# A change to a kernel

A Trainium2 kernel in raw Bass. Each change is traced through the code before it is run; then its result is given, and at the end why.

## The inputs

From the reference program:

~~~python
kernel_name = 'mk_decoder_postln_d2_seqx_r4_8726a9'
~~~

The reference program's inputs, by name, type and shape:

~~~text
x: float32 [4, 512, 256]
ctx_768: float32 [4, 64, 192]
mask_BxS2_bk0: bool [4, 64]
mask_BxS_bf1: bool [4, 512]
mask_BxS2_bf1: bool [4, 64]
L0_attn_W_qkv: float32 [256, 768]
L0_attn_b_qkv: float32 [768]
L0_attn_W_out: float32 [256, 256]
L0_attn_b_out: float32 [256]
L0_xattn_ln_x_g: float32 [192]
L0_xattn_ln_x_b: float32 [192]
L0_xattn_ln_l_g: float32 [256]
L0_xattn_ln_l_b: float32 [256]
L0_xattn_qn_g: float32 [64]
L0_xattn_kn_g: float32 [64]
L0_xattn_Wq: float32 [256, 256]
L0_xattn_Wkv: float32 [512, 192]
L0_xattn_Wlkv: float32 [512, 256]
L0_xattn_Wo: float32 [256, 256]
L0_xattn_bo: float32 [256]
L0_ffn_Wr: float32 [256, 8]
L0_ffn_W1: float32 [8, 256, 1024]
L0_ffn_W2: float32 [8, 1024, 256]
L1_attn_Wq: float32 [256, 1024]
L1_attn_Wk: float32 [256, 1024]
L1_attn_Wv: float32 [256, 1024]
L1_attn_pre_proj: float32 [16, 16]
L1_attn_post_proj: float32 [16, 16]
L1_attn_mem_k: float32 [16, 16, 64]
L1_attn_mem_v: float32 [16, 16, 64]
L1_attn_Wo: float32 [1024, 256]
L1_attn_bo: float32 [256]
L1_xattn_Wq: float32 [256, 128]
L1_xattn_Wk: float32 [192, 128]
L1_xattn_Wv: float32 [192, 256]
L1_xattn_W_film_in: float32 [256, 512]
L1_xattn_b_film_in: float32 [512]
L1_xattn_W_film_out: float32 [256, 512]
L1_xattn_b_film_out: float32 [512]
L1_xattn_g_norm_in: float32 [256]
L1_xattn_b_norm_in: float32 [256]
L1_xattn_g_norm_out: float32 [256]
L1_xattn_b_norm_out: float32 [256]
L1_xattn_g_ffn: float32 [256]
L1_xattn_b_ffn: float32 [256]
L1_xattn_W1: float32 [256, 1024]
L1_xattn_b1: float32 [1024]
L1_xattn_W2: float32 [1024, 256]
L1_xattn_b2: float32 [256]
L1_xattn_log_dt: float32 [256]
L1_xattn_A_re: float32 [256, 64]
L1_xattn_A_im: float32 [256, 64]
L1_xattn_C_re: float32 [256, 64]
L1_xattn_C_im: float32 [256, 64]
L1_xattn_D_skip: float32 [256]
L1_xattn_mod_gate: float32 []
L1_ffn_router_w: float32 [256, 64]
L1_ffn_router_b: float32 [64]
L1_ffn_w1: float32 [64, 256, 64]
L1_ffn_b1: float32 [64, 64]
L1_ffn_w2: float32 [64, 64, 256]
L1_ffn_b2: float32 [64, 256]
L1_ffn_sw1: float32 [2, 256, 512]
L1_ffn_sb1: float32 [2, 512]
L1_ffn_sw2: float32 [2, 512, 256]
L1_ffn_sb2: float32 [2, 256]
~~~

## The kernel

This version passes the check below. Parts that the changes do not touch are left out, as marked.

~~~python
from contextlib import ExitStack
import numpy as np
import concourse.bass as bass
from concourse import mybir
F32 = mybir.dt.float32
I32 = mybir.dt.int32
U8 = mybir.dt.uint8
ACT = mybir.ActivationFunctionType
ALU = mybir.AluOpType
AX = mybir.AxisListType
P = 128
B, S, D = 4, 512, 256
# ... lines 13 to 177 left out
        py = [ps(f"py{i}", [P, D]) for i in range(2)]
# ... lines 179 to 568 left out
        pC, py = misc[0:C, 0:2 * P].rearrange("p (a q) -> p a q", a=2), misc[:, D:2 * D]
# ... lines 570 to 909 left out
        before = sb("before", [P, P])
# ... lines 911 to 1073 left out
        py = [ps(f"py{i}", [P, D]) for i in range(2)]
# ... lines 1075 to 1169 left out
                        act.activation(h[j % 2][:, half * 512:half * 512 + 512], ph[half][:], ACT.Relu).then_inc(h_done, 1)
                def result(j):
                    act.wait_ge(y_full, j + 1)
                    if j >= 3:
                        act.wait_ge(y_stored[j % 3], 16 * (j // 3))
                    act.copy(ys[:, j % 3, :], py[j % 2][:]).then_inc(y_done, 1)
                rows(0)
                rows(1)
                relu(0)
                for j in range(SLOTS):
                    if j + 1 < SLOTS:
                        relu(j + 1)
                    result(j)
                    if j + 2 < SLOTS:
                        rows(j + 2)
                    c, k = j // K.PIECES, j % K.PIECES
                    if c < CHUNKS and k == 1:
                        K.growth(act, c)
                    if c < CHUNKS and k == 2:
                        K.waves(act, c)
            @block.vector
            def _(dve):
                for j in range(SLOTS):
                    if j >= 2:
                        dve.wait_ge(y_full, j - 1)
                    for half in range(2):
                        dve.wait_ge(h_turned, 2 * j + half + 1)
                        dve.tensor_copy(hT[j % 2][:, half * HF:half * HF + HF, :], pT[half][:]).then_inc(hT_ready, 1)
                    if j // K.PIECES < CHUNKS:
                        K.piece(dve, j // K.PIECES, j % K.PIECES)
H1, DH1 = 16, 64
INNER1 = H1 * DH1
MEM = 16
TOP1 = 64
R8 = P // H1
NR = P // R8
HIDE = -1e30
GONE = -3e38
ORDER = (0, 3, 1, 2)
KEYS1 = MEM + S
KK1 = INNER1 // P
CH1 = KEYS1 // P + 1
STEPS1 = NR // 2
GROUPS1 = B * NT
PAIRS1 = GROUPS1 * STEPS1
def l1_group(n):
    return n // NT, ORDER[n % NT]
def l1_tile(g):
    n, r = g // NR, g % NR
    i = ORDER[n % NT]
    return n, i, r, MEM + i * P + R8 * (r + 1)
def l1_units(k):
    b, pos, s = k // (NT * STEPS1), k // STEPS1 % NT, k % STEPS1
    if k == -1:
        return [("q", 0, m) for m in range(KK1)] + [("k", 0, m) for m in range(KK1)] + [("s", 0, j) for j in range(8)]
    if k < 0 or k >= PAIRS1:
        return []
    if pos == 0:
        return [("s", 1, 2 * s + a) for a in range(2)] if b == 0 and s < 4 else []
    if pos == 1:
        if s < 2:
            return [("v", b, 5 * s + m) for m in range(5)]
        j = (s - 2) % 3
        return [("s", NT * b + 2 + (s - 2) // 3, x) for x in ((0, 1, 2), (3, 4, 5), (6, 7))[j]]
    if b + 1 == B:
        return []
    if pos == 2:
        return ([("q", b + 1, 2 * s + a) for a in range(2)] if s < 4 else
                [("k", b + 1, 2 * (s - 6) + a) for a in range(2)] if s >= 6 else [])
    if s < 2:
        return [("k", b + 1, 2 * (s + 2) + a) for a in range(2)]
    if s < 4:
        return [("s", NT * (b + 1), 4 * (s - 2) + a) for a in range(4)]
    return [("s", NT * (b + 1) + 1, 2 * (s - 4) + a) for a in range(2)]
def l1_fills(unit):
    kind, n, j = unit
    return 1 if kind != "s" else 4 if l1_group(n)[1] == NT - 1 else 2
def l1_heads(k):
    n = k // STEPS1 - 1
    s = k % STEPS1
# ... lines 1250 to 1259 stand in the diff
        return [n]
    if n >= 1 and s == 0 and (n - 1) % NT != 0 and n - 1 < GROUPS1 - 1:
        return [n - 1]
    return []
def l1_attention(nc, G):
    with ExitStack() as ctx:
        sb, ps, sem = buffers(nc, ctx, "a1")
        wo = sb("wo", [P, KK1, D])
        w = sb("w", [P, KD, INNER1])
        xv = sb("xv", [P, KD, P])
        ones = sb("ones", [1, P])
        bo = sb("bo", [1, D])
        mv = sb("mv", [MEM, INNER1])
        cut = sb("cut", [P, R8])
        kpre = sb("kpre", [P, P])
        kpost = sb("kpost", [P, P])
        kp = sb("kp", [P, 4, P])
        kT = sb("kT", [P, KK1, KEYS1])
        qT = G.branch[:].rearrange("p t d -> p (t d)").rearrange("p (m s) -> p m s", m=KK1)
        v = sb("v", [P, CH1, INNER1])
        aT_small = sb("aT_small", [P, 2, H1, P])
        aT_large = sb("aT_large", [P, NT, H1, P])
        edge = sb("edge", [P, 2, H1, 2 * R8])
        stage = sb("stage", [P, 2, 2 * KEYS1])
        rows = sb("rows", [P, 4, KEYS1])
        mixed = sb("mixed", [P, 4, KEYS1])
        rest = sb("rest", [P, 2, KEYS1])
        least = sb("least", [P, 2])
        probs = sb("probs", [P, 4, CH1 * P])
        best = sb("best", [P, 2, TOP1 // 8, 8])
        negmax = sb("negmax", [P, 4])
        den = sb("den", [P, 4])
        rden = sb("rden", [P, 4])
        cT = sb("cT", [P, KK1, P])
        wk0 = aT_large[:].rearrange("p c h q -> p (c h q)")[:, 0:KD * INNER1].rearrange("p (k n) -> p k n", k=KD)
        psc = [ps(f"psc{i}", [P, 512]) for i in range(2)]
        pmix = ps("pmix", [P, 2, 512])
        pat = ps("pat", [P, 8, P])
        pO = [ps(f"pO{i}", [P, 512]) for i in range(2)]
        loaded, mk_loaded, w_loaded, wk_loaded = sem("loaded"), sem("mk_loaded"), sem("w_loaded"), sem("wk_loaded")
        kron, padded, v_padded = sem("kron"), sem("padded"), sem("v_padded")
        sc_full, sc_read, stage_out = sem("sc_full"), sem("sc_read"), [sem(f"stage_out{i}") for i in range(2)]
        rows_in = [sem(f"rows_in{i}") for i in range(4)]
        mix_full, mixed_ready, cut_done, top_ready = sem("mix_full"), sem("mixed_ready"), sem("cut_done"), sem("top_ready")
        neg_ready, sums_ready, kp_ready = sem("neg_ready"), sem("sums_ready"), sem("kp_ready")
        zeroed, post_full, aT_ready, o_full, o_read = (
            sem("zeroed"), sem("post_full"), sem("aT_ready"), sem("o_full"), sem("o_read"))
        dve_steps, found, compared, masked, inverted = (
            sem("dve_steps"), sem("found"), sem("compared"), sem("masked"), sem("inverted"))
        d = G.dram
        scale = DH1 ** -0.5
        BANK = 512
        HALF = KEYS1 // 2
        NG = 2 * PAIRS1
        LAST = TOP1 // 8 - 1
        def cuts(n):
            return [(0, n, 0)] if n <= BANK else [(0, HALF, 0), (HALF, n, 1)]
        def mix_banks(g):
            return {0, 1} if l1_tile(g)[3] > BANK else {g % 2}
        def chunks(g):
            return -(-l1_tile(g)[3] // P)
        def post_banks(g):
            return {0, 1} if chunks(g) > 4 else {g % 2}
        def before(g, banks):
            return max((x + 1 for x in range(max(g - 3, 0), g) if banks(x) & banks(g)), default=0)
        def searched(g):
            return l1_tile(g)[3] > TOP1
        def turned_over(g):
            return TOP1 < l1_tile(g)[3] <= TOP1 + 6 * R8
        def searches(g):
            return sum(searched(x) for x in range(g))
        def group_of_aT(n):
            return aT_small if ORDER[n % NT] < 2 else aT_large
        first_fill, first_unit = {}, {}
        fills, units = 0, 0
        for k in range(-1, PAIRS1):
            for u in l1_units(k):
                first_fill[u] = fills
                fills += l1_fills(u)
                if u[0] == "s":
# ... lines 1340 to 1345 left out
        with nc.Block() as block:
            @block.sync
            def _(sp):
                def weights(name, to, signal):
                    sp.dma_start(to, d[f"L1_attn_{name}"].rearrange("(k p) n -> p k n", p=P)).then_inc(signal, 16)
# ... lines 1351 to 1368 left out
                weights("Wq", w[:], w_loaded)
                weights("Wk", wk0, wk_loaded)
# ... lines 1371 to 1386 left out
                weights("Wv", w[:], w_loaded)
                for k in range(-3, PAIRS1):
# ... lines 1389 to 1394 left out
                    b, pos, s = k // (NT * STEPS1), k // STEPS1 % NT, k % STEPS1
                    if k >= 0 and b + 1 < B:
                        if (pos, s) == (1, 3):
                            sp.wait_ge(sc_full, fills_to(("v", b, 9)))
                            weights("Wq", w[:], w_loaded)
                        if (pos, s) == (2, 4):
                            sp.wait_ge(sc_full, fills_to(("q", b + 1, KK1 - 1)))
                            weights("Wk", w[:], w_loaded)
                        if (pos, s) == (3, 2):
                            sp.wait_ge(sc_full, fills_to(("k", b + 1, KK1 - 1)))
                            weights("Wv", w[:], w_loaded)
            LOADS = 16 * (1 + 2 * R8 + 3)
            @block.tensor
            def _(pe):
# ... lines 1409 to 1435 left out
                    for k in range(KD):
                        at = b * S + c * P - MEM
                        x = xv[:, k, :] if c == 0 else G.xT[:, k, at:at + rows_]
                        ins = pe.matmul(out[0:rows_, :], x, w[:, k, half], start=(k == 0), stop=(c > 0 and k == KD - 1))
                    if c == 0:
                        ins = pe.matmul(out[:], G.ident[0:MEM, :], mv[:, half], start=False, stop=True)
                    full(ins)
                def scores(n, j):
                    b, i = l1_group(n)
                    wd = MEM + (i + 1) * P
                    for a in range(2):
                        r = slice(64 * a, 64 * a + 64)
                        for lo, hi in ((0, wd),) if wd <= BANK else ((0, HALF), (HALF, wd)):
                            out = bank()
                            full(pe.matmul(out[:, 0:hi - lo], qT[r, j, i * P:(i + 1) * P], kT[r, j, lo:hi],
                                           start=True, stop=True))
                def mix(g):
                    wd = l1_tile(g)[3]
                    pe.wait_ge(rows_in[g % 4], 16 * (g // 4 + 1))
                    if before(g, mix_banks):
                        pe.wait_ge(mixed_ready, before(g, mix_banks))
                    for lo, hi, piece in cuts(wd):
                        at = piece if wd > BANK else g % 2
                        ins = pe.matmul(pmix[:, at, 0:hi - lo], kpre[:], rows[:, g % 4, lo:hi], start=True, stop=True)
                    ins.then_inc(mix_full, 1)
                def post(g):
                    pe.wait_ge(kp_ready, g + 1)
                    if before(g, post_banks):
                        pe.wait_ge(aT_ready, before(g, post_banks))
                    at = 0 if chunks(g) > 4 else 4 * (g % 2)
                    for c in range(chunks(g)):
                        ins = pe.matmul(pat[:, at + c, :], probs[:, g % 4, c * P:(c + 1) * P], kp[:, g % 4, :],
                                        start=True, stop=True)
                    ins.then_inc(post_full, 1)
                def heads(n, j):
                    b, i = l1_group(n)
                    if j % 4 == 0:
                        pe.wait_ge(aT_ready, NR * (n + 1))
                        pe.wait_ge(sc_read, fills_to(("v", b, 9)))
                        if n_out[0] >= 2:
                            pe.wait_ge(o_read, n_out[0] - 1)
                    out, aT = pO[n_out[0] % 2], group_of_aT(n)
                    at = (j % 4) * P
                    for c in range(i + 1):
                        for a in range(2):
                            h = 2 * j + a
                            pe.matmul(out[64 * a:64 * a + 64, at:at + P], v[:, c, h * DH1:(h + 1) * DH1], aT[:, c, h, :],
                                      start=(c == 0), stop=False)
                    for a in range(2):
                        h = 2 * j + a
                        ins = pe.matmul(out[64 * a:64 * a + 64, at + P - 2 * R8:at + P], v[:, i + 1, h * DH1:(h + 1) * DH1],
                                        edge[:, n % 2, h, :], start=False, stop=True)
                    if j % 4 == 3:
                        ins.then_inc(o_full, 1)
                        n_out[0] += 1
                def output(n):
                    b, i = l1_group(n)
                    pe.wait_ge(o_read, n_out[0])
                    out = pO[n_out[0] % 2]
                    for m in range(KK1):
                        pe.matmul(out[:, 0:D], cT[:, m, :], wo[:, m, :], start=(m == 0), stop=False)
                    pe.matmul(out[:, 0:D], ones[:], bo[:], start=False, stop=False)
                    pe.matmul(out[:, 0:D], G.ident[:], G.x[:, b * NT + i, :], start=False, stop=True).then_inc(o_full, 1)
                    n_out[0] += 1
                def side(k):
                    for kind, x, j in l1_units(k):
                        if kind == "s":
                            scores(x, j)
                        elif kind == "v":
                            values(x, j)
                        else:
                            project(kind, x, j)
                def products(k):
                    for n in l1_outs(k):
                        output(n)
                    for n, j in l1_heads(k):
                        heads(n, j)
                pe.wait_ge(mk_loaded, 32)
                side(-1)
                pe.wait_ge(loaded, LOADS)
# ... lines 1516 to 1522 stand in the diff
                        if k + 2 < PAIRS1:
                            mix(2 * (k + 2) + a)
# ... lines 1525 to 1532 stand in the diff
            @block.scalar
            def _(act):
                n_fill, n_out = [0], [0]
                def empty(to, columns):
                    act.wait_ge(sc_full, n_fill[0] + 1)
                    act.copy(to, psc[n_fill[0] % 2][columns]).then_inc(sc_read, 1)
                    n_fill[0] += 1
                def scores(u):
                    _, n, j = u
                    b, i = l1_group(n)
                    wd = MEM + (i + 1) * P
                    x = first_unit[u]
                    if x >= 2:
                        act.wait_ge(stage_out[x % 2], 16 * (x // 2))
                    for a in range(2):
                        for lo, hi in ((0, wd),) if wd <= BANK else ((0, HALF), (HALF, wd)):
                            empty(stage[:, x % 2, a * wd + lo:a * wd + hi], (slice(0, P), slice(0, hi - lo)))
                def values(b, m):
                    c, half = m // 2, slice(m % 2 * 512, m % 2 * 512 + 512)
                    n = NT * b - 1
                    if m == 0 and n >= 0:
                        act.wait_ge(o_full, 3 * n + 2)
                    if m == 0 and n < 0:
                        act.wait_ge(padded, 4)
                    rows_ = P if c < NT else MEM
                    empty(v[0:rows_, c, half], (slice(0, rows_), slice(0, 512)))
                def mixed_out(g):
                    wd = l1_tile(g)[3]
                    act.wait_ge(mix_full, g + 1)
                    if g >= 4 and searched(g - 4):
                        act.wait_ge(masked, searches(g - 3))
                    elif g >= 4:
                        act.wait_ge(sums_ready, g - 3)
                    for lo, hi, piece in cuts(wd):
                        at = piece if wd > BANK else g % 2
                        ins = act.activation(mixed[:, g % 4, lo:hi], pmix[:, at, 0:hi - lo], ACT.Copy,
                                             scale=-1.0 if turned_over(g) else 1.0)
                    ins.then_inc(mixed_ready, 1)
                def negated(g):
                    act.wait_ge(top_ready, g + 1)
                    top, sign = (least[:, g % 2:g % 2 + 1], 1.0) if turned_over(g) else (best[:, g % 2, 0, 0:1], -1.0)
                    act.activation(negmax[:, g % 4:g % 4 + 1], top, ACT.Identity, scale=sign * scale).then_inc(neg_ready, 1)
                def exps(g):
                    n, i, r, wd = l1_tile(g)
                    x = mixed[:, g % 4, 0:wd]
                    if searched(g):
                        act.wait_ge(masked, searches(g + 1))
                        x = probs[:, g % 4, 0:wd]
                    if g >= 4:
                        act.wait_ge(post_full, g - 3)
                    act.wait_ge(zeroed, 4 * n + min(r + 1, 4))
                    act.wait_ge(neg_ready, g + 1)
                    act.activation(probs[:, g % 4, 0:wd], x, ACT.Exp, bias=negmax[:, g % 4:g % 4 + 1],
                                   scale=-scale if turned_over(g) else scale,
                                   accum_out=den[:, g % 4:g % 4 + 1]).then_inc(sums_ready, 1)
                def post_out(g):
                    n, i, r, wd = l1_tile(g)
                    act.wait_ge(post_full, g + 1)
                    if r == 0 and n >= 2:
                        act.wait_ge(o_full, 3 * (n - 2) + 2)
                    at = 0 if chunks(g) > 4 else 4 * (g % 2)
                    q = slice(R8 * r, R8 * r + R8)
                    ins = act.copy(group_of_aT(n)[:, 0:i + 1, :, q],
                                   pat[:, at:at + i + 1, :].rearrange("p c (q h) -> p c h q", h=H1))
                    if chunks(g) > i + 1:
                        e = R8 * (r - NR + 2)
                        ins = act.copy(edge[:, n % 2, :, e:e + R8],
                                       pat[:, at + i + 1, :].rearrange("p (q h) -> p h q", h=H1))
                    ins.then_inc(aT_ready, 1)
                def heads(j):
                    if j % 4 == 3:
                        act.wait_ge(o_full, n_out[0] + 1)
                        act.copy(cT[:, j - 3:j + 1, :].rearrange("p m q -> p (m q)"), pO[n_out[0] % 2][:]
                                 ).then_inc(o_read, 1)
                        n_out[0] += 1
                def output(n):
                    b, i = l1_group(n)
                    act.wait_ge(o_full, n_out[0] + 1)
                    act.copy(G.x[:, b * NT + i, :], pO[n_out[0] % 2][:, 0:D]).then_inc(o_read, 1)
                    n_out[0] += 1
                def side(k):
                    for u in l1_units(k):
                        kind, x, j = u
                        if kind == "s":
                            scores(u)
                        elif kind == "v":
                            values(x, j)
                        else:
                            to = qT[:, j, :] if kind == "q" else kT[:, j, MEM:]
                            empty(to, (slice(0, P), slice(0, 512)))
                def products(k):
                    for n in l1_outs(k):
                        output(n)
# ... lines 1626 to 1634 stand in the diff
                            mixed_out(2 * (k + 1) + a)
                        if 0 <= k < PAIRS1:
                            negated(2 * k + a)
# ... lines 1638 to 1645 stand in the diff
            @block.gpsimd
            def _(pool):
                pool.memset(kpre[:], 0.0).then_inc(padded, 1)
                pool.memset(kpost[:], 0.0).then_inc(padded, 1)
                pool.memset(xv[:], 0.0).then_inc(padded, 1)
                pool.memset(v[:, NT, :], 0.0).then_inc(padded, 1)
                pool.memset(ones[:], 1.0).then_inc(kron, 1)
                pool.wait_ge(padded, 4)
                pool.wait_ge(loaded, LOADS)
                def weights(k):
                    for a in range(2):
                        g = 2 * k + a
                        pool.wait_ge(inverted, k + 1)
                        if g >= 4:
                            pool.wait_ge(post_full, g - 3)
                        pool.tensor_scalar(kp[:, g % 4, :], kpost[:], rden[:, g % 4:g % 4 + 1], None, ALU.mult
                                           ).then_inc(kp_ready, 1)
                for k in range(-1, PAIRS1):
                    n, s = k // STEPS1, k % STEPS1
                    if k >= 0 and n % NT == 0 and s == 2:
                        b = n // NT
                        if b >= 1:
                            pool.wait_ge(sc_full, fills_to(("v", b - 1, 1)))
                        pool.tensor_copy(xv[:, :, MEM:P], G.xT[:, :, b * S:b * S + P - MEM]).then_inc(v_padded, 1)
                    for a in range(2):
                        g = 2 * (k + 1) + a
                        if g < NG:
                            pool.wait_ge(mixed_ready, g + 1)
                            wd = l1_tile(g)[3]
# ... lines 1675 to 1688 stand in the diff
                            wd = l1_tile(g)[3]
                            p, x = probs[:, g % 4, 0:wd], mixed[:, g % 4, 0:wd]
                            if g >= 4:
                                pool.wait_ge(post_full, g - 3)
                            pool.wait_ge(zeroed, 4 * n + min(2 * s + a + 1, 4))
                            pool.wait_ge(found, searches(g + 1))
                            if turned_over(g):
                                ins = pool.tensor_scalar(p, x, best[:, a, LAST, 0:1], -HIDE, ALU.is_gt, ALU.mult)
                            else:
                                ins = pool.tensor_scalar(p, x, best[:, a, LAST, 7:8], HIDE, ALU.is_lt, ALU.mult)
                            ins.then_inc(compared, 1)
                    for a in range(2):
                        g = 2 * k + a
                        if k >= 0 and searched(g):
                            wd = l1_tile(g)[3]
# ... lines 1704 to 1709 stand in the diff
                count = [0]
                def signal(ins):
                    count[0] += 1
                    ins.then_inc(dve_steps, 1)
                    return count[0]
                def after(step):
                    dve.wait_ge(dve_steps, step)
                def invert(k):
                    x = slice(2 * k % 4, 2 * k % 4 + 2)
                    dve.wait_ge(sums_ready, 2 * k + 2)
                    if k >= 2:
                        dve.wait_ge(kp_ready, 2 * (k - 1))
                    dve.reciprocal(rden[:, x], den[:, x]).then_inc(inverted, 1)
                for pair in range(PAIRS1):
                    lanes = [(a, 2 * pair + a, l1_tile(2 * pair + a)[3]) for a in range(2)]
                    last = [0, 0]
                    rows_of = [mixed[:, g % 4, 0:wd] for _, g, wd in lanes]
                    over = turned_over(2 * pair)
                    rounds = [(wd - TOP1) // R8 if over else LAST for _, _, wd in lanes]
                    for a, g, wd in lanes:
                        dve.wait_ge(cut_done, g + 1)
                        if g >= 2:
                            dve.wait_ge(neg_ready, g - 1)
                        if over:
                            dve.tensor_reduce(least[:, a:a + 1], rows_of[a], AX.X, ALU.min).then_inc(top_ready, 1)
                            last[a] = signal(dve.max(best[:, a, 0, :], rows_of[a]))
# ... lines 1736 to 1743 stand in the diff
                            if q > rounds[a]:
                                continue
                            if q == 1 and not over:
                                dve.wait_ge(top_ready, g + 1)
                            else:
                                after(last[a])
                            last[a] = signal(dve.match_replace(
                                rest[:, a, 0:wd], best[:, a, q - 1, :], rows_of[a] if q == 1 else rest[:, a, 0:wd],
                                GONE))
                        for a, g, wd in lanes:
                            if q > rounds[a]:
                                continue
                            after(last[a])
                            if q < rounds[a]:
                                last[a] = signal(dve.max(best[:, a, q, :], rest[:, a, 0:wd]))
                            else:
# ... lines 1760 to 1767 stand in the diff
FR = 512
FT = FR // P
def s4d_spectrum(nc, G, kf):
    with ExitStack() as ctx:
        sb, ps, sem = buffers(nc, ctx, "ss")
        kl = sb("kl", [P, NT, D])
        dft = sb("dft", [P, NT, 2 * FR])
        pf = [ps(f"pf{i}", [P, 512]) for i in range(2)]
        loaded, spectrum, stored = sem("loaded"), sem("spectrum"), sem("stored")
        with nc.Block() as block:
            @block.sync
            def _(sp):
                sp.dma_start(kl[:], G.s4d_positions.rearrange("p (j d) -> p j d", j=NT)).then_inc(loaded, 16)
                sp.dma_start(dft[:], G.dram["c_dft"].rearrange("(k p) f -> p k f", p=P)).then_inc(loaded, 16)
            @block.scalar
            def _(act):
                for n in range(2 * FT):
                    act.wait_ge(spectrum, n + 1)
                    act.copy(kf[:, n, :], pf[n % 2][:, 0:D]).then_inc(stored, 1)
            @block.tensor
            def _(pe):
                pe.wait_ge(loaded, 32)
                for m in range(2 * FT):
                    if m >= 2:
                        pe.wait_ge(stored, m - 1)
                    for k in range(NT):
                        ins = pe.matmul(pf[m % 2][:, 0:D], dft[:, k, m * P:(m + 1) * P], kl[:, k, :],
                                        start=(k == 0), stop=(k == NT - 1))
                    ins.then_inc(spectrum, 1)
def modulation_attention(nc, G, cT):
    with ExitStack() as ctx:
        sb, ps, sem = buffers(nc, ctx, "ma")
        wq = sb("wq", [P, KD, HV * DV])
        wk = sb("wk", [PC, 2, HV * DV])
        wv = sb("wv", [PC, 2, D])
        vmask = sb("vmask", [1, B * C], U8)
        tmask = sb("tmask", [P, TT], U8)
        keep = sb("keep", [P, TT])
        hide = sb("hide", [1, B, HV, C])
        ones = sb("ones", [1, P])
        qT = sb("qT", [P, B * S])
        kd = sb("kd", [P, B, HV, C])
        v = sb("v", [C, B, D])
        sc = sb("sc", [P, 2, HV, C])
        rest = sb("rest", [P, 2, HV, C])
        best = sb("best", [P, TOPV // 8, HV, 8])
        e = sb("e", [P, 2, HV, C])
        den = sb("den", [P, HV])
        mean = sb("mean", [P, 2, C])
        mT = sb("mT", [C, B * S])
        pp = [ps(f"pp{i}", [P, 512]) for i in range(2)]
        psc = [ps(f"psc{i}", [P, 512]) for i in range(2)]
        pt = [ps(f"pt{i}", [P, 512]) for i in range(2)]
        loaded, hidden, cleared = sem("loaded"), sem("hidden"), sem("cleared")
        full, emptied, kfull, kready = sem("full"), sem("emptied"), sem("kfull"), sem("kready")
        scored, shifted, exped, meaned, turned, stored = (
            sem("scored"), sem("shifted"), sem("exped"), sem("meaned"), sem("turned"), sem("stored"))
        dve_steps, mixed, cstored = sem("dve_steps"), sem("mixed"), sem("cstored")
        d = G.dram
        scale = DV ** -0.5
        with nc.Block() as block:
            @block.sync
            def _(sp):
                sp.dma_start(wq[:], d["L1_xattn_Wq"].rearrange("(k p) n -> p k n", p=P)).then_inc(loaded, 16)
                sp.dma_start(wk[:], d["L1_xattn_Wk"].rearrange("(k p) n -> p k n", p=PC)).then_inc(loaded, 16)
                sp.dma_start(wv[:], d["L1_xattn_Wv"].rearrange("(k p) n -> p k n", p=PC)).then_inc(loaded, 16)
                sp.dma_start(vmask[:], d["mask_BxS2_bf1"].rearrange("(a b) c -> a (b c)", a=1)).then_inc(loaded, 16)
                with nc.allow_non_contiguous_dma(reason="2048 bytes of a mask onto partitions"):
                    for b in range(B):
                        sp.dma_start(tmask[:, b * NT:(b + 1) * NT],
                                     d["mask_BxS_bf1"][b].rearrange("(t p) -> p t", p=P)).then_inc(loaded, 16)
            @block.tensor
            def _(pe):
                pe.wait_ge(loaded, 128)
                for n in range(B):
                    if n >= 2:
                        pe.wait_ge(emptied, n - 1)
                    for k in range(KD):
                        ins = pe.matmul(pp[n % 2][:], wq[:, k, :], G.xT[:, k, n * S:(n + 1) * S],
                                        start=(k == 0), stop=(k == KD - 1))
# ... lines 1848 to 2029 left out
def convolve(nc, G, cT, kf):
    with ExitStack() as ctx:
# ... lines 2032 to 2046 left out
        py = [ps(f"py{i}", [P, 512]) for i in range(2)]
# ... lines 2048 to 2053 left out
        def pair(p, j):
            return G.branch[:, :, :].rearrange("p (b j) d -> p b j d", b=B)[:, 2 * p:2 * p + 2, j, :]
        with nc.Block() as block:
# ... lines 2057 to 2065 left out
            def _(pe):
                pe.wait_ge(loaded, 96)
                pe.wait_ge(one, 1)
                for p in range(2):
                    for m in range(FT):
# ... lines 2071 to 2073 left out
                        for c in range(2):
                            for k in range(NT):
                                f = (c * FT + m) * P
                                ins = pe.matmul(pf[n % 2][:, c, :], dft[:, k, f:f + P], pair(p, k),
# ... lines 2078 to 2094 left out
            def _(pool):
                pool.wait_ge(loaded, 96)
                for p in range(2):
# ... lines 2098 to 2105 left out
                    for j in range(NT):
# ... lines 2107 to 2109 left out
                        pool.tensor_tensor(sk[:, n % 2], pair(p, j), skip[:].unsqueeze(1).to_broadcast([P, 2, D]),
# ... lines 2111 to 2160 left out
        py = [ps(f"py{i}", [P, 512]) for i in range(4)]
# ... lines 2162 to 2280 left out
        py = [ps(f"py{i}", [P, 512]) for i in range(2)]
# ... lines 2282 to 2374 left out
        py = [ps(f"py{i}", [P, 512]) for i in range(NT)]
# ... lines 2376 to 2561 left out
~~~

## The check

Each version is built for the chip and then run in the instruction-level simulator with its race detector on. The run must end, and the outputs must be finite and agree with the reference within bounds. A version can fail by a data race, a semaphore race, a deadlock, NaN or inf, wrong values, a read of memory that it has not written, or a refusal by the build. The simulator fills memory that was never written with NaN and refuses most reads of bytes that still belong to an earlier tile. The race detector takes semaphore waits and drains, with what follows from them, as order. Queue order serves between TensorE's matmuls and transposes, except in the row-tile case below; on another engine it does not order a compute instruction's write after an earlier compute instruction's read, whatever the distance. It also counts as data races, when nothing orders them, two engines on one PSUM bank and 32-partition quadrant, reads included; two matmuls from different row tiles of one tiling mode into one bank and quadrant; and two Pool instructions in which different Q7 cores both read or both write the same 16 partitions, the cores being counted from each operand's start partition. A wait on an engine's compute instruction covers its earlier compute instructions. Most reads of SBUF or PSUM bytes last written under another tensor's name are refused, padding included.

## Change 1, to the kernel above

~~~diff
--- before.py
+++ after.py
@@ -1250,10 +1250,10 @@
     if n < 0 or n >= GROUPS1:
         return []
     if n == GROUPS1 - 1:
-        return [(n, j) for j in range(8)] if s == 0 else []
+        return [(n, j) for j in range(8)] if s == 1 else []
     if n % NT == 0:
         return [(n, 2 * (s - 2) + a) for a in range(2)] if 2 <= s < 6 else []
-    return [(n, s)]
+    return [] if s == 0 else [(n, s - 1)] if s < STEPS1 - 1 else [(n, s - 1), (n, s)]
 def l1_outs(k):
     n, s = k // STEPS1 - 1, k % STEPS1
     if n >= 0 and n % NT == 0 and s == 6:
@@ -1516,7 +1516,7 @@
                 pe.wait_ge(kron, 1)
                 def wide(k):
                     return 0 <= k < PAIRS1 and l1_tile(2 * k)[3] > BANK
-                for k in range(-2, PAIRS1 + 1):
+                for k in range(-2, PAIRS1 + 2):
                     if wide(k + 1):
                         mix(2 * (k + 1) + 1)
                     for a in range(1 if wide(k + 2) else 2):
@@ -1525,8 +1525,8 @@
                     if k >= 0:
                         side(k)
                     for a in range(2):
-                        if k >= 1:
-                            post(2 * (k - 1) + a)
+                        if k >= 2:
+                            post(2 * (k - 2) + a)
                     if k >= 0:
                         products(k)
                 output(GROUPS1 - 1)
@@ -1626,9 +1626,9 @@
                     for n, j in l1_heads(k):
                         heads(j)
                 side(-1)
-                for k in range(-1, PAIRS1 + 1):
+                for k in range(-1, PAIRS1 + 2):
                     for a in range(2):
-                        if k >= 1:
+                        if 1 <= k <= PAIRS1:
                             exps(2 * (k - 1) + a)
                     for a in range(2):
                         if k + 1 < PAIRS1:
@@ -1638,8 +1638,8 @@
                     if k >= 0:
                         side(k)
                     for a in range(2):
-                        if k >= 1:
-                            post_out(2 * (k - 1) + a)
+                        if k >= 2:
+                            post_out(2 * (k - 2) + a)
                     if k >= 0:
                         products(k)
                 output(GROUPS1 - 1)
@@ -1675,14 +1675,15 @@
                             x = mixed[:, g % 4, wd - R8:wd]
                             pool.tensor_tensor(x, x, cut[:], ALU.subtract if turned_over(g) else ALU.add
                                                ).then_inc(cut_done, 1)
+                    if k >= 2:
+                        weights(k - 2)
+                    for a in range(2):
                         g = 2 * k + a
                         if k >= 0 and s < 2:
                             if g >= 4:
                                 pool.wait_ge(post_full, g - 3)
                             i = l1_group(n)[1]
                             pool.memset(probs[:, g % 4, i * P:(i + 2) * P], 0.0).then_inc(zeroed, 1)
-                    if k >= 1:
-                        weights(k - 1)
                     for a in range(2):
                         g = 2 * k + a
                         if k >= 0 and searched(g):
@@ -1704,6 +1705,7 @@
                             p, x = probs[:, g % 4, 0:wd], mixed[:, g % 4, 0:wd]
                             pool.wait_ge(compared, searches(g + 1))
                             pool.tensor_tensor(p, x, p, ALU.add).then_inc(masked, 1)
+                weights(PAIRS1 - 2)
                 weights(PAIRS1 - 1)
             @block.vector
             def _(dve):
@@ -1736,8 +1738,8 @@
                         else:
                             dve.max(best[:, a, 0, :], rows_of[a]).then_inc(top_ready, 1)
                     if lanes[0][2] <= TOP1:
-                        if pair >= 1:
-                            invert(pair - 1)
+                        if pair >= 2:
+                            invert(pair - 2)
                         continue
                     for q in range(1, max(rounds) + 1):
                         for a, g, wd in lanes:
@@ -1760,8 +1762,9 @@
                                 if searches(g - 1):
                                     dve.wait_ge(masked, searches(g - 1))
                                 dve.max(best[:, a, LAST, :], rest[:, a, 0:wd]).then_inc(found, 1)
-                        if q == min(rounds[0], TOP1 // 16) and pair >= 1:
-                            invert(pair - 1)
+                        if q == min(rounds[0], TOP1 // 16) and pair >= 2:
+                            invert(pair - 2)
+                invert(PAIRS1 - 2)
                 invert(PAIRS1 - 1)
 HV, DV = 4, 32
 TOPV = 32
~~~

### Trace

1. Hunks in order.
- `l1_heads`: the last group's heads move from s == 0 to s == 1. Groups with n % NT != 0 run j = s-1 for s = 1..6, and j = 6, 7 at s = 7.
- PE loop: end goes to PAIRS1+2, and `post` takes pair k-2. Touches pat, kp, probs, post_full.
- Act loop: same end, `exps` gated by `1 <= k <= PAIRS1`, `post_out` takes pair k-2. Touches aT, edge, aT_ready.
- Pool: `weights(k - 2)` now stands before the probs memset, and two tail calls are added. Touches kp, kp_ready, zeroed.
- DVE: `invert(pair - 2)` in both places, plus two tail calls. Touches den, rden, inverted.
No buffer, shape or semaphore is added.

2. Counts. With B = 4 and NT = 4, GROUPS1 = 16, STEPS1 = 8, PAIRS1 = 128. DVE inverts 0..125 inside the loop, then 126 and 127: 128 increments. Pool k = 2..127 gives weights 0..125, then 126 and 127: 256 kp_ready. PE k = 2..129 posts pairs 0..127. Act k = 1..128 runs exps 0..127, and k = 2..129 runs post_out 0..127. All totals agree.

3. Does every invert site fire? For pair 3 the lane widths are 72 and 80 and `over` holds, so rounds = [1, 2]; `q == min(rounds[0], TOP1 // 16)` hits at q = 1. Normal pairs have rounds of 7 and hit at q = 4. Widths up to 64 take the `continue` branch, which also inverts. Each pair from 2 on inverts exactly once.

4. Heads. Group n's last pair is 8n+7, posted at k = 8n+9, which is 8(n+1)+1, so s = 1. `heads` at j = 0 waits `aT_ready, NR * (n + 1)`. In iteration s = 1 both PE post and act post_out precede `products`, so that wait can be met. Groups with n % NT == 0 start at s = 2, later still. For the final group, k = 129 gives n = 15, s = 1: post(127) comes first, then all eight heads. At k = 128, s = 0 gives no heads and `l1_outs` gives [14], so output(14) precedes heads(15). The eight heads of an ordinary group finish at s = 7 and their output comes at the next s == 0, keeping o_full at heads, heads, output per group. PE and act use the same lists, so `n_out` stays aligned.

5. Are loop tails in bounds? At k = 128 and 129, `wide` is false by `k < PAIRS1`, the visible `if k + 2 < PAIRS1` stops mix, `l1_units` returns [], and act's mixed_out and negated are gated. Nothing indexes past pair 127.

6. Can probs be overwritten early, now that post is later? exps on pair k-1 reuses the slots of pair k-3 and waits `post_full, g - 3`, i.e. post(g-4). At k = 10: g = 18, needs post_full 15, so post(14), pair 7, in PE iteration 9. Pool's memset and compare on pair k likewise wait for post of pair k-2. At k = 8: memset g = 16 waits post_full 13, post(12), pair 6, PE iteration 8. Slots are guarded by index, not by distance, so the data are protected.

7. Does that memset wait close a cycle? post(12) waits kp_ready 13, from weights(6). The new pool order issues `weights(k - 2)` = weights(6) before the memset at k = 8. Weights(6) waits inverted 7, from invert(6) inside DVE pair 8. That needs sums_ready 14 (exps(6), act iteration 7) and cut_done for pair 8 (pool iteration 7). Its kp_ready 10 comes from weights(4), pool iteration 6. The cycle that the old order would have formed is absent.

8. Remaining waits in a middle trip k. PE opens with mix(k+2), which needs mixed_out(k+1) in act iteration k, behind exps(k-1). Those need masked and zeroed for pair k-1 (pool iteration k-1) and post of pair k-3 (PE iteration k-1). mixed_out(k+1) needs masked or sums_ready of pair k-1, both already reached. A wide odd lane is mixed at the head of PE iteration k. Act negated(k) needs DVE pair k's first max, behind cut_done from pool iteration k-1; DVE pair k-1's closing max needs masked no later than pair k-2. PE side(k) pairs with act side(k), which comes before post_out. All edges point to an earlier iteration or an earlier place in the same one.

9. Start: at k = 2, pool cut(3) needs mixed_out(3), which waits for sums_ready 3 and 4 from exps(1), just issued; exps(1) needs pool's k = 1 memset, whose g = 2, 3 skip post_full. weights(0) needs invert(0), run by DVE pair 2 through the `continue` branch. Then post(0) goes.
Tail: invert(127) needs kp_ready 252, reached by weights(125) at pool k = 127. weights(126) needs post_full 249 and 250 (pair 124, PE 126); weights(127) needs pair 125, PE 127. No mutual wait.

10. den has four columns and is now read one pair later. exps(k-1) overwrites den of pair k-3, yet no direct wait on `inverted` stands there. Is the write ordered? exps waits post(g-4); that matmul waits kp_ready, whose pool instruction waits `inverted, k + 1` for the same pair. So the reciprocal has read den first. rden: invert(k) waits `kp_ready, 2 * (k - 1)`, all of weights(k-2), the last user of its columns. kp: `pool.wait_ge(post_full, g - 3)` covers its reuse.

11. negmax and mixed: negated(k) overwrites the columns read by exps(k-2). It waits top_ready, from a DVE max behind cut_done, behind mixed_ready of pair k, which act issues after exps(k-2). A wait on an act instruction covers its earlier ones. That spacing did not change.

12. PSUM. Trainium skill, page "PSUM — Partial Sum Buffer": two engines on one bank and quadrant collide, reads included. pat is two banks; post waits `aT_ready, before(g, post_banks)`. Five-chunk g overlaps both banks and waits for post_out(g-1); narrow g waits for post_out(g-2). Both follow g. In PE iteration k an odd five-chunk post waits for act's even post_out, which follows only side(k), already issued by PE. pO keeps its o_read waits.

13. aT and edge are refilled from post_out r == 0 under `o_full, 3 * (n - 2) + 2`. Group n-2's heads end at k = 8(n-1)+7 at the latest, and group n's post_out starts at 8n+2. For v, act's `o_full, 3 * n + 2` with n = NT*b-1 falls at k = 8(NT*b+1), one iteration after those heads end. cT: the next copy waits for an o_full that PE issues after output, which had read it.

14. The sync loop's body for rows and stage is left out; no hunk alters it, and its printed waits name sc_full only. No new operand form appears, so legality is unchanged.

15. Weighing: no fault found. The riskiest access is exps overwriting den while the delayed reciprocal may still read it; `pe.wait_ge(kp_ready, g + 1)` behind `pool.wait_ge(inverted, k + 1)` closes it. The deadlock risk is closed by `weights(k - 2)` standing before the memset. The forecast is that this version passes.

Verdict before the run: it passes the check (chance of passing: 92 in 100).

### Result

The version passed the check. It also gave the right result on a Trainium2 chip.

## Why change 1 passed

A near version deadlocked:

~~~text
DeadlockException: Deadlock detected!
simulate(): machine quiescent with 10 timeline(s) still parked — deadlock:
  Core 0: PL waits for PE, PE waits for PL.
  The program has branches, so an instruction said to be still to come may never run.
  Core 0: PL is stuck at I-18809 (Memset, kernel.py:1683): a1_post_full (Sem253) is 12 and must be >= 13. PE I-10584 (Matmult, kernel.py:1467) would add 1, but comes 1 instruction after I-10583, where PE is stuck; 243 more instructions would add to it.
[cut]
~~~

From that version to this one:

~~~diff
--- before.py
+++ after.py
@@ -1676,4 +1676,7 @@
                             pool.tensor_tensor(x, x, cut[:], ALU.subtract if turned_over(g) else ALU.add
                                                ).then_inc(cut_done, 1)
+                    if k >= 2:
+                        weights(k - 2)
+                    for a in range(2):
                         g = 2 * k + a
                         if k >= 0 and s < 2:
@@ -1682,6 +1685,4 @@
                             i = l1_group(n)[1]
                             pool.memset(probs[:, g % 4, i * P:(i + 2) * P], 0.0).then_inc(zeroed, 1)
-                    if k >= 2:
-                        weights(k - 2)
                     for a in range(2):
                         g = 2 * k + a
~~~

The delicate place is Pool at pair 8, the first memset of `probs` that has to wait. With s = 0 and g = 16, `pool.wait_ge(post_full, g - 3)` needs `post_full` 13, so post(12), of pair 6. That post waits `pe.wait_ge(kp_ready, g + 1)`, which is 13, and only weights(6) brings it there.

`post` and `invert` now lag two pairs, so weights(6) is called in Pool iteration 8 itself. `weights(k - 2)` therefore has to precede the memset, as this version has it.

The near version puts that call after the memset, and keeps each lane's memset in the loop of the cuts; nothing else differs. Its message shows the result: Pool stuck at the Memset with `a1_post_full` 12, needing 13, and Pool and PE waiting on each other. Weights 0 to 5 give `kp_ready` 12, and posts 0 to 11 give `post_full` 12. I-10583, where PE is stuck, is likely the wait on `kp_ready`; the printed part does not name its semaphore.

In the passing kernel the memset stood before `weights(k - 1)`, but weights(6) had already run in iteration 7.

The delayed reads of `den` hold as well: `exps` waits for post(g-4), which follows `kp_ready`, which follows `inverted` of the same pair. That `weights(k - 2)` must precede the memset follows from the code's waits, and the message confirms it; the message says nothing of `den`.

The trace in hindsight. Step 7 decided it, tracing weights(6) before the memset at k = 8; the near run stops at the `post_full` 13 that step 6 names.

Step 1 says that two tail calls are added on Pool and two on DVE; the diff adds one on each, since `weights(PAIRS1 - 1)` and `invert(PAIRS1 - 1)` were already there. Steps 8 and 11 take `top_ready` from a DVE max; for turned-over pairs it comes from the `tensor_reduce`. Neither slip changes a count or an order.

Step 12 has three false statements. "Both follow g": post_out(g-1) and post_out(g-2) precede post(g). "Narrow g waits for post_out(g-2)": the first narrow g after a five-chunk tile waits for post_out(g-1), since that tile holds both banks. The even post_out "follows only side(k)": in act iteration k it also follows exps(k-1), the mixed_out calls and negated(k). Step 8 already covers those waits, so the conclusion stands.

Step 14 rested on left-out sync lines; the pass settles that doubt for the simulator, and the chip run separately gave right values.

To carry over. When a stage of a software pipeline is delayed by one iteration, find every wait on that stage's result and check that the call feeding it still comes earlier on the waiting engine's own queue, at the first iteration where the wait is active.
